# A change to a kernel

A Trainium2 kernel in raw Bass. Each change is traced through the code before it is run; then its result is given, and at the end why.

## The inputs

From the reference program:

~~~python
kernel_name = 'mk_xattn_ffn_d1_seqx_r8_4426e5'
~~~

The reference program's inputs, by name, type and shape:

~~~text
x: float32 [64, 128, 128]
ctx_1024: float32 [64, 120, 128]
mask_BxS2_bf0: bool [64, 120]
L0_xattn_Wq: float32 [128, 128]
L0_xattn_bq: float32 [128]
L0_xattn_Wk: float32 [128, 128]
L0_xattn_bk: float32 [128]
L0_xattn_Wv: float32 [128, 128]
L0_xattn_bv: float32 [128]
L0_xattn_Wo: float32 [128, 128]
L0_xattn_bo: float32 [128]
L0_ffn_Wr: float32 [8, 128]
L0_ffn_W1: float32 [8, 128, 512]
L0_ffn_b1: float32 [8, 512]
L0_ffn_W2: float32 [8, 512, 128]
L0_ffn_b2: float32 [8, 128]
~~~

## The kernel

This version passes the check below. Parts that the changes do not touch are left out, as marked.

~~~python
from contextlib import ExitStack
import concourse.bass as bass
from concourse import mybir
F32 = mybir.dt.float32
F32R = mybir.dt.float32r
U32 = mybir.dt.uint32
I32 = mybir.dt.int32
BF16 = mybir.dt.bfloat16
ALU = mybir.AluOpType
ACT = mybir.ActivationFunctionType
AX = mybir.AxisListType
P = 128
MASKED = -float(2**100)
EPS = 1e-5
class At:
    def __init__(self, pair, parity):
        self.pair, self.parity = pair, parity
# ... lines 18 to 20 left out
    def count(self, each, more=0):
        return self.pair * (2 * each) + (self.parity * each + more)
    def uses(self, each, more=0):
        return self.pair * each + (each + more)
def moe_attention(nc, x, ctx, mask, Wq, bq, Wk, bk, Wv, bv, Wo, bo, Wr, W1, b1, W2, b2, out):
    B, S, D = x.shape
    KL = ctx.shape[1]
    E, _, HID = W1.shape
# ... lines 29 to 35 stand in the diff
    NTOK = B * S
    TN = TB // P
    NT = (2 * NTOK + E * (TB - 1)) // TB
    REGION = NTOK + TB
    SPARE = E * REGION
# ... lines 41 to 44 left out
    N2 = 2 * S
    K2 = 2 * KL
    KW = 256
    with ExitStack() as st:
        sb = lambda name, shape, dt=F32: st.enter_context(nc.sbuf_tensor(name, shape, dt))
        sem = lambda name: st.enter_context(nc.semaphore(name))
        two = lambda name: [sem(f"{name}{k}") for k in range(2)]
        xres = sb("xres", [P, B, D])
        x2s = sb("x2s", [P, N2])
        ctxin = [sb(f"ctxin{k}", [KL, 2, D]) for k in range(2)]
        xn = [sb(f"xn{k}", [P, 2, D]) for k in range(2)]
        rows = [sb(f"rows{k}", [P, 2, 2, ROW]) for k in range(2)]
# ... lines 57 to 67 stand in the diff
        pt_all = [sb(f"pt{k}", [P, J, S]) for k in range(NP)]
        pt = [p[0:KL] for p in pt_all]
        mx = sb("mx", [P, 2, G, J])
        negm = [sb(f"negm{k}", [J * G * 2, 2, S], F32R) for k in range(2)]
        ots = [sb(f"ots{k}", [P, G, S]) for k in range(2)]
# ... lines 73 to 92 stand in the diff
        ident = sb("ident", [P, P])
        wrT = sb("wrT", [P, E])
        wrraw = sb("wrraw", [E, D])
# ... lines 96 to 113 left out
        before = sb("before", [P, E], BF16)
# ... lines 115 to 143 left out
        b1tile = [sb(f"b1tile{k}", [P, HC]) for k in range(2)]
        b2tile = [sb(f"b2tile{k}", [P, 1]) for k in range(2)]
        idt = [sb(f"idt{k}", [P, TN], I32) for k in range(2)]
        idn = [sb(f"idn{k}", [P, TN], I32) for k in range(2)]
# ... lines 148 to 157 stand in the diff
        NY = 4
        wflat = flat(wsp, "p k w n").bitcast(F32).rearrange("p (k b d) -> p k b d", k=NY, b=TN)
        yin = [pt_all, [wflat[:, k] for k in range(NY)]]
        bank = [st.enter_context(nc.psum_tensor(f"bank{k}", [P, 512], F32)) for k in range(8)]
        wide = bank[0:3]
        scores = bank[3:5]
        heads = bank[5]
        small = bank[6:8]
        ysum = (bank[5], bank[7])
# ... lines 167 to 181 stand in the diff
        ot_taken, ott_full, rc_done, on_done = sem("ot_taken"), sem("ott_full"), sem("rc_done"), sem("on_done")
        ont_full, ont_taken, wo_full, x1_done = sem("ont_full"), sem("ont_taken"), sem("wo_full"), sem("x1_done")
        x2t_full, x2t_taken, rl_full, rl_taken = sem("x2t_full"), sem("x2t_taken"), sem("rl_full"), sem("rl_taken")
        top_max, top_sub, top_exp, top_chain, routed = (sem(k) for k in ("top_max", "top_sub", "top_exp", "top_chain", "routed"))
        pos_full, pos_taken, pos_chain, pos_done, hot_done, kept = (
            sem(k) for k in ("pos_full", "pos_taken", "pos_chain", "pos_done", "hot_done", "kept"))
        scat, rows2, ids_done = two("scat"), sem("rows2"), sem("ids_done")
        zrow_done, spare_done, b_in = sem("zrow_done"), sem("spare_done"), sem("b_in")
        wraw_in, wsplit, wsave = sem("wraw_in"), sem("wsplit"), sem("wsave")
        cnt_full, tables, tail_done = sem("cnt_full"), sem("tables"), sem("tail_done")
        x_tile, w1_tile, w2_tile, y_out = two("x_tile"), two("w1_tile"), two("w2_tile"), two("y_out")
        xt_full, xt_hi, xt_lo, id_done, idn_done = (sem(k) for k in ("xt_full", "xt_hi", "xt_lo", "id_done", "idn_done"))
        h_full, h_hi, h_val, h_lo = sem("h_full"), sem("h_hi"), sem("h_val"), sem("h_lo")
# ... lines 195 to 199 left out
        maskd = nc.dram_tensor("maskd", (B, KL), F32R, kind="Internal").ap()
# ... lines 201 to 218 left out
        def alone(eng, semaphore, value):
            if not isinstance(value, int):
                value = eng.to_reg(value)
                eng.wait_ge(ident_done, 2)
            eng.wait_ge(semaphore, value)
# ... lines 224 to 227 left out
        def exists(s, back):
            return s is None or 0 <= s + back < NCH
        block = st.enter_context(nc.Block())
        @block.sync
        def _(sp):
            def load_x(c):
                sp.dma_start(xres[:, bass.ds(c.count(2), 2), :],
                             x[bass.ds(c.count(2), 2), :, :].rearrange("b s d -> s b d")).then_inc(x_in[c.parity], 16)
            load_x(At(0, 0))
# ... lines 237 to 243 stand in the diff
            sp.dma_start(braw[E * HC:E * HC + E, :], b2).then_inc(b_in, 16)
            sp.dma_start(bvb[:, :], bv.rearrange("(a n) -> a n", a=1).to_broadcast([P, D])).then_inc(w_in2, 16)
            sp.dma_start(bob[:, :], bo.rearrange("(a n) -> a n", a=1).to_broadcast([P, D])).then_inc(w_in2, 16)
            def load_ctx(c):
                sp.dma_start(ctxin[c.parity][:, :, :],
                             ctx[bass.ds(c.count(2), 2), :, :].rearrange("b s d -> s b d")).then_inc(ctx_in[c.parity], 16)
# ... lines 250 to 253 left out
            sp.dma_start(maskd.bitcast(F32), maskf[:, :].bitcast(F32)).then_inc(mask_dram, 16)
            sp.wait_ge(mask_dram, 16)
            sp.wait_ge(zrow_done, 2)
            sp.dma_start(xd[SPARE:SPARE + TB, :].rearrange("(p n) w -> p n w", p=P), zrows[:, :, :]).then_inc(spare_done, 16)
            def slot(s, n):
                if n in WSLOTS:
                    e = WSLOTS[n]
                    if e >= 1:
                        sp.wait_ge(wsplit, 2 * e)
# ... lines 263 to 276 stand in the diff
                    load_x(s + 4)
# ... lines 278 to 300 stand in the diff
            slots(sp, slot)
            sp.wait_ge(tables, 1)
            for e in range(E):
                row = sp.value_load(tab_t[0:1, e:e + 1], min_val=0, max_val=SPARE - TB)
                sp.dma_start(xd[bass.ds(row, TB), :].rearrange("(p n) w -> p n w", p=P), zrows[:, :, :]).then_inc(tail_done, 16)
# ... lines 306 to 312 left out
            def step(t, n):
                ahead = range(0, 4) if n == -1 else (3,)
                for d in ahead:
                    if has(n, d - 1):
                        em = expert(t + (d - 1))
                    if has(n, d):
                        f = t + d
                        e = expert(f)
                        row = sp.value_load(tab_r[0:1, bass.ds(f.count(1), 1)], min_val=0, max_val=SPARE)
# ... lines 322 to 348 left out
            def load_y(k, q):
                for i in range(2):
                    sp.dma_start(yin[i][k][:, :, :],
                                 yd[bass.ds(q * TB + i * NTOK, TB), :].rearrange("(b t) d -> t b d", t=P)).then_inc(y_in[k], 16)
# ... lines 353 to 359 left out
        def _(pool):
            g = nc.gpsimd
            g.memset(ident[:, :], 0.0).then_inc(ident_done, 1)
            pool.wait_ge(ident_done, 1)
# ... lines 364 to 371 stand in the diff
            for k in range(2):
                g.memset(vs[k][:, :, :, DH:DH + 1], 1.0).then_inc(vs_zero, 1)
# ... lines 374 to 379 left out
            g.memset(zrows[:, :, D:D + 1].bitcast(I32), NOWHERE).then_inc(zrow_done, 1)
            for k in range(2):
                g.memset(rows[k][:, :, :, D:ROW], 0.0).then_inc(kept, 1)
# ... lines 383 to 388 left out
            def slot(s, n):
                if exists(n, 2):
# ... lines 391 to 394 left out
                    for b in range(2):
                        xb = xres[:, bass.ds(c.count(2, b), 1), :]
                        last = g.tensor_tensor(xb, xb, bob[:, :].rearrange("p (a d) -> p a d", a=1), ALU.add)
                    last.then_inc(xbo_done, 1)
                if exists(n, 2):
# ... lines 400 to 406 stand in the diff
                if n in WSLOTS:
                    e = WSLOTS[n]
# ... lines 409 to 411 left out
                    g.tensor_scalar(wsp[:, 0], hid[:], 1.0, 0.0, ALU.mult, ALU.add).then_inc(wsplit, 1)
                    pool.wait_ge(wsplit, 2 * e + 1)
                    g.tensor_tensor(wsp[:, 1], hid[:], wsp[:, 0], ALU.subtract).then_inc(wsplit, 1)
                if exists(n, -1):
# ... lines 416 to 418 left out
                    g.tensor_scalar(rw[:, :, 1, 0:D], rw[:, :, 0, 0:D], 1.0, 0.0, ALU.mult, ALU.add).then_inc(rows2, 1)
# ... lines 420 to 459 left out
        def _(dve):
            v = nc.vector
            chain = [0]
            def link(ins):
                chain[0] += 1
                ins.then_inc(dve_chain, 1)
                dve.wait_ge(dve_chain, chain[0])
            def put(ins):
                chain[0] += 1
                ins.then_inc(dve_chain, 1)
            def settle():
                dve.wait_ge(dve_chain, chain[0])
            def normalise(m, first):
                s, k = m
                src = small[0][:, :].rearrange("p (h r) -> p h r", h=H)
# ... lines 475 to 481 left out
                v.tensor_tensor(on[:], src[:, :, 0:DH],
                                rden[:].rearrange("p g (j a) -> p (g j) a", a=1).to_broadcast([P, H, DH]),
                                ALU.mult).then_inc(on_done, 1)
            def residual(m):
# ... lines 486 to 488 left out
                xb = xres[:, bass.ds(s.count(2, k), 1), :].rearrange("p a d -> p (a d)")
                v.tensor_tensor(xb, small[1][:, 0:D], xb, ALU.add).then_inc(x1_done, 1)
            def slot(s, n):
# ... lines 492 to 514 stand in the diff
                        return
# ... lines 516 to 530 left out
                def route(k):
                    if not exists(n, -2):
                        return
                    if k == 0:
                        dve.wait_ge(rl_taken, r.count(1, 1))
                        v.tensor_copy(pick[:, :].rearrange("p (b k) -> p b k", b=2), tidx[:, :, 0:2]).then_inc(top_chain, 1)
                    elif k == 1:
                        dve.wait_ge(top_exp, r.count(1, 1))
                        v.tensor_reduce(tsum[:, :], tope[:], op=ALU.add, axis=AX.X).then_inc(top_chain, 1)
                    elif k == 2:
                        dve.wait_ge(top_chain, r.count(6, 2))
                        v.reciprocal(tinv[:, :], tsum[:, :]).then_inc(top_chain, 1)
                    elif k == 3:
                        if exists(n, -3):
                            dve.wait_ge(pos_done, r.count(1))
                        for b in range(2):
                            last = v.tensor_tensor(hot[:, b], pick[:, 2 * b:2 * b + 2].rearrange("p (k a) -> p k a", a=1).to_broadcast([P, 2, E]),
                                                   eidx[:].rearrange("p (a e) -> p a e", a=1).to_broadcast([P, 2, E]), ALU.is_equal)
                        last.then_inc(top_chain, 1)
                    elif k == 4:
                        dve.wait_ge(top_chain, r.count(6, 4))
                        v.tensor_tensor(rows[r.parity][:, :, :, D + 1], tope[:, :, 0:2],
                                        tinv[:].rearrange("p (b a) -> p b a", a=1).to_broadcast([P, 2, 2]),
                                        ALU.mult).then_inc(routed, 1)
                        if exists(n, -3):
                            dve.wait_ge(pos_chain, r.count(3))
                        v.tensor_tensor(taken[:], hot[:, :, 0, :], hot[:, :, 1, :], ALU.add).then_inc(top_chain, 1)
                    else:
                        dve.wait_ge(top_chain, r.count(6, 5))
                        v.tensor_tensor(taken2[:, :], taken[:, 0, :], taken[:, 1, :], ALU.add).then_inc(top_chain, 1)
# ... lines 561 to 592 left out
                def norm_x1():
                    if exists(n, -1):
# ... lines 595 to 598 left out
                        if exists(n, -3):
                            dve.wait_ge(scat[m.parity], m.uses(64, -64))
                        for b in range(2):
                            last = v.tensor_scalar(rows[m.parity][:, b:b + 1, 0, 0:D], xres[:, bass.ds(m.count(2, b), 1), :],
                                                   mv[:, 2 + b, 0:1], ys[1][:, 2 + b:3 + b], ALU.subtract, ALU.mult)
                        last.then_inc(ln2_done, 1)
# ... lines 605 to 616 stand in the diff
                    residual((s, -1))
                route(4)
                todo = []
                if exists(n, 3):
                    f = s + 3
                    dve.wait_ge(x_in[f.parity], f.uses(16))
# ... lines 623 to 634 left out
                route(5)
                if todo:
                    alone(dve, ln_chain, (s + 3).count(LN, 1))
# ... lines 638 to 656 stand in the diff
                        newton(2 * u + 3)
# ... lines 658 to 673 left out
                if exists(n, -1):
# ... lines 675 to 685 left out
                    v.tensor_tensor(topd[:], top[:], top[:, :, 0:1].to_broadcast([P, 2, E]), ALU.subtract).then_inc(top_sub, 1)
# ... lines 687 to 694 stand in the diff
            link(v.memset(stats[:], 1.0))
            dve.wait_ge(ident_done, 2)
# ... lines 697 to 725 stand in the diff
            dve.wait_ge(bo_done, 3)
# ... lines 727 to 741 stand in the diff
            v.tensor_copy(wrT[:, :], small[0][:, 0:E]).then_inc(prep, 1)
            dve.wait_ge(kept, 9)
            put(v.tensor_copy(tri[:, :], trif[:, :]))
# ... lines 745 to 793 left out
            def combine(k, it):
                q = it * NY + k
                dve.wait_ge(y_in[k], it * 32 + 32)
                for i, done in enumerate((fin_a, fin_b)):
# ... lines 798 to 800 left out
                    v.tensor_tensor(xb, yin[i][k][:, :, :], xb, ALU.add).then_inc(done, 1)
            with dve.Fori(0, NQ // NY) as it:
                for k in range(NY):
                    combine(k, it)
# ... lines 805 to 827 stand in the diff
                    if t >= NP or n != 0:
                        act.wait_ge(pv_done, s.count(8, t - NP + 1))
                    a.activation(pt[t % NP][:].rearrange("p j q -> p (j q)"), scores[t % 2][0:KL, :], ACT.Exp,
# ... lines 831 to 839 stand in the diff
                    if t < 7:
# ... lines 841 to 850 stand in the diff
                        act.wait_ge(v_full, c.count(1, 1))
                        if n is None or n >= 1:
                            act.wait_ge(pv_done, s.count(8))
                        a.activation(vs[c.parity][:, :, :, 0:DH].rearrange("p b h d -> p (b h) d"),
                                     small[0][0:KL, 0:2 * D].rearrange("p (b h d) -> p (b h) d", b=2, h=H), ACT.Copy).then_inc(v_taken, 1)
                    if t == 2 and exists(n, 2):
                        f = s + 2
                        act.wait_ge(tx_full, f.count(1, 1))
                        if n is None or n >= 0:
                            act.wait_ge(hl_done, s.count(1, 1))
                            act.wait_ge(v_full, s.count(1, 1))
                        a.activation(xcT[f.parity][:, 0:N2 + K2], small[1][:, 0:N2 + K2], ACT.Copy).then_inc(tx_taken, 1)
# ... lines 863 to 893 left out
            def step(t, n):
# ... lines 895 to 897 left out
                for c in range(HC):
                    if has(n, 1):
                        if c == 0:
                            act.wait_ge(w1_tile[f.parity], f.uses(32))
                        bias = b1tile[f.parity][:, c:c + 1]
# ... lines 903 to 910 left out
            with act.Fori(0, NQ) as q:
                act.wait_ge(fin_b, q + 1)
                act.dma_start(out[bass.ds(q * TN, TN), :, :].rearrange("b s d -> s b d"),
                              xres[:, bass.ds(q * TN, TN), :]).then_inc(out_done, 16)
            act.wait_ge(out_done, 16 * NQ)
        @block.tensor
        def _(pe):
            t_ = nc.tensor
            pe.wait_ge(ident_done, 2)
            pe.wait_ge(w_in, 7 * 16)
            pe.wait_ge(b_in, 32)
            t_.transpose(small[0][:, 0:E], wrraw[:, :], ident[0:E, 0:E]).then_inc(wr_T, 1)
            nb = E * (HC + 1)
            t_.transpose(small[0][:, E:E + nb], braw[:, :], ident[0:nb, 0:nb]).then_inc(wr_T, 1)
            pe.wait_ge(w_in2, 32)
# ... lines 926 to 955 stand in the diff
                    pe.wait_ge(nm_split, 2)
                elif n != -1:
                    pe.wait_ge(on_done, (c + -1).count(2))
                for b in range(2):
                    last = t_.matmul(small[0][0:KL, b * D:(b + 1) * D],
                                     xcT[c.parity][:, N2 + b * KL:N2 + (b + 1) * KL], wraw[:, 2, :], start=True, stop=True)
                last.then_inc(v_full, 1)
# ... lines 963 to 967 left out
            def turn_on(s, k):
                pe.wait_ge(on_done, s.count(2, k + 1))
                t_.transpose(small[1][:, 0:S], on[:].rearrange("p h d -> p (h d)"), ident[:, :]).then_inc(ont_full, 1)
# ... lines 971 to 991 stand in the diff
                if g == 0 and not (n == 0 and b == 0):
                    pe.wait_ge(ot_taken, s.count(2, b))
                for j in range(J):
                    last = t_.matmul(heads[R * j:R * j + R, g * S:(g + 1) * S], vs[s.parity][:, b, G * g + j, :],
                                     pt[t % NP][:, j, :], start=True, stop=True, tile_position=(0, R * j))
# ... lines 997 to 1012 stand in the diff
                    turn_on(s, -1)
# ... lines 1014 to 1018 left out
                for t in range(8):
                    if exists(n, 0):
# ... lines 1021 to 1030 stand in the diff
                        pe.wait_ge(ctx_in[f.parity], f.uses(16))
                        if exists(n, -1):
# ... lines 1033 to 1035 left out
                        for b in range(2):
                            t_.transpose(small[1][:, b * S:(b + 1) * S], xn[f.parity][:, b, :], ident[:, :])
# ... lines 1038 to 1046 stand in the diff
                        else:
                            pe.wait_ge(x1_done, s.count(2, 0) if exists(n, -1) else 2 * NCH)
# ... lines 1049 to 1051 left out
                        for b in range(2):
                            dst = small[1][:, 16 + b * E:16 + (b + 1) * E]
# ... lines 1054 to 1070 left out
                    if exists(n, -1) and t == 6:
                        pe.wait_ge(ln2_done, s.count(1))
                        pe.wait_ge(on_done, s.count(2, 1 if exists(n, 0) else 0))
                        for b in range(2):
                            last = t_.transpose(small[0][:, b * S:(b + 1) * S], rows[1 - s.parity][:, b, 0, 0:D], ident[:, :])
                        last.then_inc(x2t_full, 1)
# ... lines 1077 to 1083 stand in the diff
                            pe.wait_ge(on_done, 1)
                        else:
                            pe.wait_ge(x2t_taken, s.count(1))
                        t_.transpose(small[0][0:J * G * 2, 0:S], mx[:].rearrange("p b g j -> p (b g j)"), ident[:, :]).then_inc(nm_full, 1)
# ... lines 1088 to 1169 left out
~~~

## The check

Each version is built for the chip and then run in the instruction-level simulator with its race detector on. The run must end, and the outputs must be finite and agree with the reference within bounds. A version can fail by a data race, a semaphore race, a deadlock, NaN or inf, wrong values, a read of memory that it has not written, or a refusal by the build. The simulator fills memory that was never written with NaN and refuses most reads of bytes that still belong to an earlier tile.

## Change 1, to the kernel above

~~~diff
--- before.py
+++ after.py
@@ -29,7 +29,9 @@
     H, DH = 16, 8
     G, J = 4, 4
     R = 32
-    HI2, MHI, MLO, MSK = 16, 24, 25, 26
+    MSK, MHI, MLO = 96, 100, 104
+    USED = 112
+    UNITS, PROJ = 9, 5
     NCH = B // 2
     HC = HID // P
     TB = 512
@@ -57,11 +59,9 @@
         xcT = [sb(f"xcT{k}", [P, N2 + KW]) for k in range(2)]
         xcTh = [sb(f"xcTh{k}", [P, N2 + KW], F32R) for k in range(2)]
         xcTl = [sb(f"xcTl{k}", [P, N2 + KW], F32R) for k in range(2)]
-        part = [sb(f"part{k}", [P, 2 * N2], F32R) for k in range(2)]
-        qs = [sb(f"qs{k}", [P, 2, G, S], F32R) for k in range(2)]
-        ks = [sb(f"ks{k}", [P, G, K2], F32R) for k in range(2)]
-        qb = [sb(f"qb{k}", [P, 2, G, J, S], F32R) for k in range(2)]
-        kb = [sb(f"kb{k}", [P, G, J, K2], F32R) for k in range(2)]
+        comp = sb("comp", [P, 4, KW], F32R)
+        dense = [sb(f"dense{k}", [P, G, 2, KW], F32R) for k in range(2)]
+        blk = [sb(f"blk{k}", [P, G, J, 2, KW], F32R) for k in range(2)]
         vs_all = [sb(f"vs{k}", [P, 2, H, R]) for k in range(2)]
         vs = [v[0:KL] for v in vs_all]
         NP = 4
@@ -73,20 +73,15 @@
         rden = sb("rden", [P, G, J])
         on = sb("on", [P, H, DH])
         onT = sb("onT", [P, S])
-        wq3 = [sb(f"wq{k}", [P, G, J, R], F32R) for k in ("hi", "lo")]
-        wk3 = [sb(f"wk{k}", [P, G, J, R], F32R) for k in ("hi", "lo")]
-        wst = [o[:].rearrange("p g (j r) -> p g j r", j=J) for o in ots]
+        wq2 = [sb(f"wq{k}", [P, D], F32R) for k in ("hi", "lo")]
+        wk2 = [sb(f"wk{k}", [P, D], F32R) for k in ("hi", "lo")]
         wraw = sb("wraw", [P, 4, D])
-        brow = sb("brow", [3, 2, D])
-        bst = [p[0:3].rearrange("p g (j r) -> p g j r", j=J) for p in pt_all]
-        augw = part[0][0:3, :].rearrange("p (g j r) -> p g j r", g=G, j=J)
-        aug = [sb(f"aug{k}", [P, G, J, R], F32R) for k in "qk"]
-        augx = [sb(f"augx{k}", [P, KW], F32R) for k in range(2)]
+        brow = sb("brow", [2, 2, D])
+        augw = sb("augw", [2, D], F32R)
+        aug = [sb(f"aug{k}", [P, D], F32R) for k in "qk"]
         ones2 = sb("ones2", [P, N2], F32R)
         masku = sb("masku", [B, KL], mask.dtype)
         maskf = sb("maskf", [B, KL], F32R)
-        keep = sb("keep", [3, 1])
-        rowsel = [sb(f"rowsel{k}", [P, 1]) for k in "qk"]
         bvb = sb("bvb", [P, D])
         bvT = sb("bvT", [P, P])
         bob = sb("bob", [P, D])
@@ -148,10 +143,10 @@
         sht = [sb(f"sht{k}", [P, TN]) for k in range(2)]
         shn = [sb(f"shn{k}", [P, TN]) for k in range(2)]
         flat = lambda t, spec: t[:].rearrange(f"{spec} -> p ({spec[2:]})")
-        kflat = [flat(kb[k], "p g j n") for k in range(2)]
+        kflat = [blk[k][:].rearrange("p g j w n -> p (g j w n)") for k in range(2)]
         wtile = [kflat[k][:, 0:4 * HID].rearrange("p (k w n) -> p k w n", k=2, w=2) for k in range(2)]
         xTh, xTl = ([kflat[k][:, 4 * HID + i * TB:4 * HID + (i + 1) * TB] for k in range(2)] for i in range(2))
-        hhl = flat(qb[0], "p b g j q").rearrange("p (k c t) -> p k c t", k=2, c=HC)
+        hhl = kflat[0][:, 4 * HID + 2 * TB:4 * HID + 2 * TB + 2 * HC * TB].rearrange("p (k c t) -> p k c t", k=2, c=HC)
         xrow = [rows[k][:].rearrange("p a b w -> p (a b) w") for k in range(2)]
         yT = flat(ots[0], "p g q")
         yrow = [vs_all[0][:, k].rearrange("p h r -> p (h r)").rearrange("p (n d) -> p n d", n=TN) for k in range(2)]
@@ -167,15 +162,15 @@
         w_in, w_in2 = sem("w_in"), sem("w_in2")
         x_in, ctx_in = two("x_in"), two("ctx_in")
         mask_in, mask_f, mask_dram = sem("mask_in"), sem("mask_f"), sem("mask_dram")
-        mask_row = two("mask_row")
         ident_done, pool_done, bo_done = sem("ident_done"), sem("pool_done"), sem("bo_done")
-        wst_zero, wst_done, wst_hi, vs_zero = sem("wst_zero"), sem("wst_done"), sem("wst_hi"), sem("vs_zero")
+        wst_hi, vs_zero = sem("wst_hi"), sem("vs_zero")
         prep = sem("prep")
         wr_T, prep2 = sem("wr_T"), sem("prep2")
         lnx_done, ln2_done, ln_chain, dve_chain = sem("lnx_done"), sem("ln2_done"), sem("ln_chain"), sem("dve_chain")
         tx_full, tx_taken, hi_done, hl_done, xbo_done = (sem(k) for k in ("tx_full", "tx_taken", "hi_done", "hl_done", "xbo_done"))
-        w_full, w_part, w_free = sem("w_full"), sem("w_part"), sem("w_free")
-        qblk, kblk, mrow = two("qblk"), two("kblk"), two("mrow")
+        w_full, w_free = sem("w_full"), sem("w_free")
+        comp_hi, comp_lo, drow_set = sem("comp_hi"), sem("comp_lo"), sem("drow_set")
+        drow, blks, mrow = two("drow"), two("blks"), two("mrow")
         v_full, v_taken = sem("v_full"), sem("v_taken")
         mx_done, nm_full, nm_split = sem("mx_done"), sem("nm_full"), sem("nm_split")
         b_full, exp_done, pv_done = sem("b_full"), sem("exp_done"), sem("pv_done")
@@ -237,7 +232,7 @@
             for k, w in enumerate((Wq, Wk, Wv, Wo)):
                 sp.dma_start(wraw[:, k, :], w).then_inc(w_in, 16)
             for k, b in enumerate((bq, bk)):
-                sp.dma_start(brow[:, k, :], b.rearrange("(a n) -> a n", a=1).to_broadcast([3, D])).then_inc(w_in, 16)
+                sp.dma_start(brow[:, k, :], b.rearrange("(a n) -> a n", a=1).to_broadcast([2, D])).then_inc(w_in, 16)
             sp.dma_start(wrraw[:, :], Wr).then_inc(w_in, 16)
             sp.dma_start(masku[:, :], mask).then_inc(mask_in, 16)
             sp.dma_start(braw[0:E * HC, :], b1.rearrange("e (c p) -> (e c) p", p=P)).then_inc(b_in, 16)
@@ -263,14 +258,6 @@
                     sp.dma_start(hid[:, 0, :], W1[e]).then_inc(wraw_in, 16)
                     sp.dma_start(hid[:, 1, :].rearrange("p (c n) -> p c n", c=HC),
                                  W2[e].rearrange("(c p) n -> p c n", p=P)).then_inc(wraw_in, 16)
-                if exists(n, 2):
-                    c = s + 2
-                    if n is None or n >= 0:
-                        sp.wait_ge(w_full, s.count(12, 4))
-                    if n is not None and n < 0:
-                        sp.wait_ge(prep, 1)
-                    sp.dma_start(augx[c.parity][2:3, 0:K2].bitcast(F32).rearrange("a (b k) -> a b k", b=2),
-                                 maskd.bitcast(F32)[bass.ds(c.count(2), 2), :].rearrange("(a b) k -> a b k", a=1)).then_inc(mask_row[c.parity], 16)
                 if exists(n, 4):
                     if exists(n, 2):
                         sp.wait_ge(lnx_done, s.count(1, 3))
@@ -278,23 +265,34 @@
                 if exists(n, 3) and (n is None or n >= -1):
                     sp.wait_ge(tx_full, s.count(1, 2))
                     load_ctx(s + 3)
+                if exists(n, 2):
+                    c = s + 2
+                    k = c.parity
+                    if n is None or n >= 0:
+                        sp.wait_ge(b_full, s.count(8, 8))
+                    else:
+                        sp.wait_ge(drow_set, 4)
+                    sp.dma_start(dense[k][MSK:MSK + J, :, 1, 0:K2].bitcast(F32),
+                                 maskd.bitcast(F32)[bass.ds(c.count(2), 2), :].rearrange("(a c b) k -> a c (b k)", a=1, c=1)
+                                 .to_broadcast([J, G, K2])).then_inc(drow[k], 16)
+                    sp.wait_ge(comp_lo, c.count(1, 1))
+                    for part, src in enumerate((comp[:, 1:4:2, :], comp[:, 1:3, :], comp[:, 0:4:3, :])):
+                        for g in range(G):
+                            sp.dma_start(dense[k][R * part:R * part + R, g].bitcast(F32),
+                                         src[R * g:R * g + R].bitcast(F32)).then_inc(drow[k], 16)
+                    sp.wait_ge(drow[k], c.uses(16 * (1 + 3 * G)))
+                    if n is not None and n < 0:
+                        sp.wait_ge(pool_done, 2)
+                    for j in range(J):
+                        sp.dma_start(blk[k][j:USED:J, :, j].bitcast(F32).rearrange("p g w n -> p g (w n)"),
+                                     dense[k][j:USED:J].bitcast(F32).rearrange("p g w n -> p g (w n)")).then_inc(blks[k], 16)
                 if exists(n, 1):
                     c = s + 1
-                    for ready, dense, blocks, done in ((2, ks, kb, kblk), (4, qs, qb, qblk)):
-                        sp.wait_ge(w_free, c.count(12, ready))
-                        if n is not None and n < 1:
-                            sp.wait_ge(pool_done, 4)
-                        for j in range(J):
-                            src, dst = (x[c.parity][R * j:R * j + R] for x in (dense, blocks))
-                            if blocks is qb:
-                                src, dst = src.rearrange("p b g q -> p (b g) q"), dst.rearrange("p b g j q -> p (b g) j q")
-                            sp.dma_start(dst[:, :, j, :].bitcast(F32), src.bitcast(F32)).then_inc(done[c.parity], 16)
                     sp.wait_ge(nm_split, c.count(2, 2))
-                    sp.wait_ge(qblk[c.parity], c.uses(64))
-                    for half in range(2):
-                        row = MHI + half
-                        sp.dma_start(qb[c.parity][row:row + 1].rearrange("a b g j q -> a (b g j) q").bitcast(F32),
-                                     negm[c.parity][:, half, :].bitcast(F32)).then_inc(mrow[c.parity], 16)
+                    for half, row in enumerate((MHI, MLO)):
+                        for b in range(2):
+                            sp.dma_start(blk[c.parity][row:row + 1, :, :, 0, b * S:(b + 1) * S].bitcast(F32).rearrange("a g j q -> a (g j) q"),
+                                         negm[c.parity][b * G * J:(b + 1) * G * J, half, :].bitcast(F32)).then_inc(mrow[c.parity], 16)
                 if n in WSLOTS:
                     sp.wait_ge(wsplit, 2 * (WSLOTS[n] + 1))
                     sp.dma_start(wd[WSLOTS[n]].bitcast(F32), wsp[:].rearrange("p k w n -> p (k w n)").bitcast(F32)).then_inc(wsave, 16)
@@ -364,8 +362,7 @@
             g.affine_select(out=ident[:, :], in_=ident[:, :], compare_op=ALU.not_equal, fill=1.0, base=0,
                             pattern=[[-1, P]], channel_multiplier=1).then_inc(ident_done, 1)
             for k in range(2):
-                g.memset(kb[k][:, :, :, :].bitcast(F32), 0.0).then_inc(pool_done, 1)
-                g.memset(qb[k][:].bitcast(F32), 0.0).then_inc(pool_done, 1)
+                g.memset(blk[k][:].bitcast(F32), 0.0).then_inc(pool_done, 1)
             for k in range(2):
                 g.memset(vs[k][:], 0.0).then_inc(vs_zero, 1)
             pool.wait_ge(vs_zero, 2)
@@ -400,7 +397,7 @@
                     k = c.parity
                     pool.wait_ge(tx_taken, c.count(1, 1))
                     if n is None or n >= 0:
-                        alone(pool, w_full, s.count(12, 4))
+                        alone(pool, w_full, s.count(UNITS, 1))
                     g.tensor_scalar(xcTh[k][:, :], xcT[k][:, :], 1.0, 0.0, ALU.mult, ALU.add).then_inc(hi_done, 1)
                     alone(pool, hi_done, c.count(1, 1))
                     g.tensor_tensor(xcTl[k][:, :], xcT[k][:, :], xcTh[k][:, :], ALU.subtract).then_inc(hl_done, 1)
@@ -492,23 +489,18 @@
                 c = s + 1
                 k = c.parity
                 LN = 14
-                if exists(n, 1) and (n is None or n >= 1):
-                    dve.wait_ge(b_full, s.count(8))
-                    dve.wait_ge(pv_done, s.count(8))
-                def unsplit(u):
-                    dve.wait_ge(w_part, c.count(4, u + 1))
-                    gs = slice(2 * (u % 2), 2 * (u % 2) + 2)
-                    if u < 2:
-                        views = ks[k][:, gs, :], *(w[:, 0:2 * KW].rearrange("p (g n) -> p g n", g=2)[:, :, 0:K2]
-                                                   for w in (wide[u % 3], part[u % 2]))
-                    else:
-                        views = qs[k][:, :, gs, :], *(w[:, 0:2 * N2].rearrange("p (g b q) -> p b g q", g=2, b=2)
-                                                      for w in (wide[u % 3], part[u % 2]))
-                    v.tensor_tensor(*views, ALU.subtract).then_inc(w_free, 1)
+                def lower_qk():
+                    if not exists(n, 2):
+                        return
+                    f = s + 2
+                    dve.wait_ge(comp_hi, f.count(1, 1))
+                    v.tensor_tensor(comp[:, 0:4:2, :], wide[PROJ % 3][:, :].rearrange("p (w n) -> p w n", w=2),
+                                    comp[:, 1:4:2, :], ALU.subtract).then_inc(comp_lo, 1)
                 def best(u):
                     b, gg = divmod(u, G)
-                    dve.wait_ge(w_full, c.count(12, 5 + u))
-                    v.tensor_reduce(mx[:, b, gg, :], wide[(4 + u) % 3][:, 0:J * KL].rearrange("p (j k) -> p j k", j=J),
+                    i = u + (u >= PROJ)
+                    dve.wait_ge(w_full, c.count(UNITS, u + 2 + (u >= PROJ and exists(n, 2))))
+                    v.tensor_reduce(mx[:, b, gg, :], wide[i % 3][:, 0:J * KL].rearrange("p (j k) -> p j k", j=J),
                                     op=ALU.max, axis=AX.X).then_inc(w_free, 1)
                 def newton(k):
                     if not todo:
@@ -605,12 +597,7 @@
                 if exists(n, -1):
                     normalise((s, -1), False)
                 route(0)
-                if exists(n, 1):
-                    unsplit(0)
-                    route(1)
-                    unsplit(1)
-                else:
-                    route(1)
+                route(1)
                 route(2)
                 route(3)
                 if exists(n, -1):
@@ -638,19 +625,17 @@
                     for b, src in todo:
                         last = v.bn_aggr(mv[:, b, :], stats[:, b, :])
                     last.then_inc(ln_chain, 1)
-                if exists(n, 1):
-                    unsplit(2)
                 if todo:
                     dve.wait_ge(ln_chain, (s + 3).count(LN, 2))
                     v.tensor_scalar(ve[:, :], mv[:, :, 1], EPS, None, ALU.add).then_inc(ln_chain, 1)
-                if exists(n, 1):
-                    unsplit(3)
                 newton(0)
                 newton(1)
                 newton(2)
                 if exists(n, 1) and (n is None or n >= 0):
                     dve.wait_ge(nm_full, c.count(1))
                 for u in range(8):
+                    if u == PROJ:
+                        lower_qk()
                     if exists(n, 1):
                         best(u)
                     if u < 4:
@@ -687,8 +672,6 @@
                 position(2)
                 norm_x()
                 position(3)
-            v.memset(wst[0][:], 0.0)
-            v.memset(wst[1][:], 0.0).then_inc(wst_zero, 1)
             put(v.memset(mv[:], 1.0))
             for k in range(2):
                 put(v.memset(xcT[k][:, N2 + K2:N2 + KW], 0.0))
@@ -697,29 +680,18 @@
             slot(At(-2, 1), -3)
             dve.wait_ge(mask_in, 16)
             v.tensor_copy(maskf[:, :], masku[:, :]).then_inc(mask_f, 1)
-            for k in range(4):
-                put(v.memset(bst[k][:], 0.0))
             put(v.memset(ones2[:].bitcast(F32), 0.0))
             for k in range(2):
-                put(v.memset(augx[k][:].bitcast(F32), 0.0))
                 put(v.memset(aug[k][:].bitcast(F32), 0.0))
             settle()
             put(v.memset(ones2[0:2, :].bitcast(F32), 1.0))
             for k in range(2):
-                put(v.memset(augx[k][0:3, :].bitcast(F32), 1.0))
-            put(v.memset(bst[2][:, :, :, MSK:MSK + 1], MASKED))
-            put(v.memset(bst[0][:, :, :, MSK:MSK + 1], 1.0))
-            put(v.memset(bst[1][:, :, :, MHI:MLO + 1], 1.0))
-            dve.wait_ge(ident_done, 2)
-            idv = ident[:, :].rearrange("p (j r) -> p j r", j=J)
-            for k, r0 in ((0, 16), (1, 8)):
-                put(v.tensor_reduce(rowsel[k][:, :], idv[:, :, r0:r0 + 8], op=ALU.add, axis=AX.XY))
+                put(v.memset(dense[k][MSK:P, :, 0].bitcast(F32), 0.0))
+                v.memset(dense[k][MSK:P, :, 1].bitcast(F32), 1.0).then_inc(drow_set, 1)
+            settle()
+            for k in range(2):
+                v.memset(dense[k][MSK:MSK + J, :, 0].bitcast(F32), MASKED).then_inc(drow_set, 1)
             dve.wait_ge(w_in, 7 * 16)
-            link(v.tensor_scalar(keep[:, :], ident[0:3, 2:3], -1.0, 1.0, ALU.mult, ALU.add))
-            for k in range(2):
-                bsrc = brow[:, k, :].rearrange("a (g j d) -> a (g j) d", g=G, j=J)
-                for c in range(3):
-                    put(v.tensor_copy(bst[k][:].rearrange("a g j r -> a (g j) r")[:, :, 8 * c:8 * c + 8], bsrc))
             dve.wait_ge(bo_done, 1)
             v.tensor_copy(bvT[:, :], bank[3][:, 0:P]).then_inc(bo_done, 1)
             dve.wait_ge(w_in2, 32)
@@ -727,15 +699,15 @@
             v.tensor_tensor(bob[:, :], bank[4][:, 0:D], bob[:, :], ALU.add).then_inc(bo_done, 1)
             settle()
             for k in range(2):
-                link(v.tensor_scalar(bst[k][:], bst[k][:], keep[:, 0:1], None, ALU.mult))
-                if k == 1:
-                    link(v.scalar_tensor_tensor(bst[3][:], bst[2][:], ident[0:3, 2:3], bst[1][:], ALU.mult, ALU.add))
-                src = bst[3] if k == 1 else bst[0]
-                link(v.tensor_scalar(augw[:], src[:], ident[0:3, 1:2], None, ALU.mult))
-                link(v.tensor_tensor(aug[k][0:3], src[:], augw[:], ALU.subtract))
-            for k, halves in enumerate((wk3, wq3)):
+                src = brow[:, k, :].rearrange("a (g j d) -> a g d j", g=G, j=J)
+                shaped = lambda t: t.rearrange("a (g d j) -> a g d j", g=G, j=J)
+                link(v.tensor_scalar(shaped(augw[:, :]), src, ident[0:2, 1:2], None, ALU.mult))
+                link(v.tensor_tensor(shaped(aug[k][0:2, :]), src, shaped(augw[:, :]), ALU.subtract))
+            for k, (raw, halves) in enumerate(((1, wk2), (0, wq2))):
                 dve.wait_ge(wst_hi, k + 1)
-                put(v.tensor_tensor(halves[1][:], wst[k][:], halves[0][:], ALU.subtract))
+                src = wraw[:, raw, :].rearrange("p (g j d) -> p g d j", g=G, j=J)
+                hi, lo = (w[:, :].rearrange("p (g d j) -> p g d j", g=G, j=J) for w in halves)
+                put(v.tensor_tensor(lo, src, hi, ALU.subtract))
             dve.wait_ge(wr_T, 2)
             put(v.tensor_copy(bsb[:, :, 0:HC], small[0][:, E:E + E * HC].rearrange("p (e c) -> p e c", e=E)))
             put(v.tensor_copy(bsb[:, :, HC:HC + 1], small[0][:, E + E * HC:2 * E + E * HC].rearrange("p (e a) -> p e a", a=1)))
@@ -805,23 +777,18 @@
         @block.scalar
         def _(act):
             a = nc.scalar
-            act.wait_ge(wst_zero, 1)
             act.wait_ge(w_in, 7 * 16)
-            for k, (raw, halves) in enumerate(((1, wk3), (0, wq3))):
-                wsrc = wraw[:, raw, :].rearrange("p (h d) -> p h d", h=H)
-                for c in range(3):
-                    a.activation(wst[k][:].rearrange("p g j r -> p (g j) r")[:, :, 8 * c:8 * c + 8], wsrc, ACT.Copy).then_inc(wst_done, 1)
-                act.wait_ge(wst_done, 3 * k + 3)
-                a.activation(halves[0][:], wst[k][:], ACT.Copy).then_inc(wst_hi, 1)
-            def halve(c, u, n):
-                if n == -1 and u == 0:
-                    act.wait_ge(prep, 1)
-                act.wait_ge(w_full, c.count(12, u + 1))
-                if u >= 2:
-                    act.wait_ge(w_free, c.count(12, u - 1))
-                width, used = ((KW, K2), (N2, N2))[u // 2]
-                dst, src = (w[:, 0:2 * width].rearrange("p (g n) -> p g n", g=2)[:, :, 0:used] for w in (part[u % 2], wide[u % 3]))
-                a.activation(dst, src, ACT.Identity, scale=rowsel[1 - u // 2][:, 0:1]).then_inc(w_part, 1)
+            for raw, halves in ((1, wk2), (0, wq2)):
+                a.activation(halves[0][:, :].rearrange("p (g d j) -> p g d j", g=G, j=J),
+                             wraw[:, raw, :].rearrange("p (g j d) -> p g d j", g=G, j=J), ACT.Copy).then_inc(wst_hi, 1)
+            def upper_qk(s, n):
+                f = s + 2
+                if n == -2:
+                    act.wait_ge(w_full, 1)
+                else:
+                    act.wait_ge(w_full, (s + 1).count(UNITS, PROJ + 2))
+                    act.wait_ge(drow[1 - f.parity], (s + 1).uses(16 * (1 + 3 * G)))
+                a.activation(comp[:, 1:4:2, :], wide[PROJ % 3][:, :].rearrange("p (w n) -> p w n", w=2), ACT.Copy).then_inc(comp_hi, 1)
             def exponentials(s, t, n):
                 if exists(n, 0):
                     act.wait_ge(b_full, s.count(8, t + 1))
@@ -831,9 +798,6 @@
                                  scale=SCALE).then_inc(exp_done, 1)
             def slot(s, n):
                 c = s + 1
-                if exists(n, 1):
-                    halve(c, 0, n)
-                    halve(c, 1, n)
                 if exists(n, -1):
                     take_on(s, -1)
                 for t in range(8):
@@ -841,10 +805,10 @@
                         exponentials(s, t, n)
                     if t == 6:
                         exponentials(s, 7, n)
-                    if t in (1, 2) and exists(n, 1):
-                        halve(c, t + 1, n)
                     if t == 4 and exists(n, 0):
                         take_heads(s, 0, n)
+                    if t == 4 and exists(n, 2):
+                        upper_qk(s, n)
                     if t == 2 and exists(n, 1):
                         if n == -1:
                             act.wait_ge(vs_zero, 4)
@@ -926,30 +890,32 @@
             t_.transpose(bank[3][:, 0:P], bvb[:, :], ident[:, :]).then_inc(bo_done, 1)
             pe.wait_ge(bo_done, 2)
             t_.matmul(bank[4][:, 0:D], bvT[:, :], wraw[:, 3, :], start=True, stop=True).then_inc(bo_done, 1)
-            def project(c, u, n):
-                k = c.parity
-                halves, cols, am = (((wk3, slice(N2, N2 + KW), aug[1]), (wq3, slice(0, N2), aug[0]))[u // 2])
-                width = (KW, N2)[u // 2]
-                if n == -1 and u == 0:
+            def unit_free(s, i, n):
+                if i >= 3:
+                    if i - 3 != PROJ:
+                        pe.wait_ge(w_free, (s + 1).count(2 * G, i - 2 - (i - 3 > PROJ)))
+                    elif exists(n, 2):
+                        pe.wait_ge(comp_lo, s.count(1, 3))
+                    else:
+                        pe.wait_ge(w_free, (s + 1).count(2 * G, i - 5))
+                elif n != -1:
+                    pe.wait_ge(w_free, s.count(2 * G, i + 6))
+                elif i == PROJ % 3:
+                    pe.wait_ge(comp_lo, 1)
+            def project(s, n):
+                f = s + 2
+                k = f.parity
+                if n == -2:
                     pe.wait_ge(prep, 1)
-                if n != -1:
-                    pe.wait_ge(w_free, c.count(12, u - 2))
-                elif u == 3:
-                    pe.wait_ge(w_free, 1)
-                if u == 0:
-                    pe.wait_ge(hl_done, c.count(1, 1))
-                    pe.wait_ge(mask_row[k], c.uses(16))
-                for gg in range(2):
-                    g = 2 * (u % 2) + gg
-                    dst = wide[u % 3][:, gg * width:(gg + 1) * width]
-                    hi, lo = (w[:, g].rearrange("p j r -> p (j r)") for w in halves)
-                    t_.matmul(dst, hi, xcTh[k][:, cols], start=True, stop=False)
-                    t_.matmul(dst, hi, xcTl[k][:, cols], start=False, stop=False)
-                    t_.matmul(dst, lo, xcTh[k][:, cols], start=False, stop=False)
-                    if u < 2:
-                        last = t_.matmul(dst, am[:, g].rearrange("p j r -> p (j r)"), augx[k][:, :], start=False, stop=True)
-                    else:
-                        last = t_.matmul(dst, am[:, g].rearrange("p j r -> p (j r)"), ones2[:, :], start=False, stop=True)
+                else:
+                    unit_free(s, PROJ, n)
+                pe.wait_ge(hl_done, f.count(1, 1))
+                for (hi, lo), cols, bias in ((wq2, slice(0, N2), aug[0]), (wk2, slice(N2, N2 + KW), aug[1])):
+                    dst = wide[PROJ % 3][:, cols]
+                    t_.matmul(dst, hi[:, :], xcTh[k][:, cols], start=True, stop=False)
+                    t_.matmul(dst, hi[:, :], xcTl[k][:, cols], start=False, stop=False)
+                    t_.matmul(dst, lo[:, :], xcTh[k][:, cols], start=False, stop=False)
+                    last = t_.matmul(dst, bias[:, :], ones2[:, :], start=False, stop=True)
                 last.then_inc(w_full, 1)
             def values(c, n):
                 if n == 0:
@@ -971,21 +937,23 @@
             def project_out(s, k):
                 pe.wait_ge(ont_taken, s.count(2, k + 1))
                 t_.matmul(small[1][:, 0:D], onT[:, :], wraw[:, 3, :], start=True, stop=True).then_inc(wo_full, 1)
-            def by_query(c, u, n):
+            def by_query(s, u, n):
+                c = s + 1
                 b, g = divmod(u, G)
+                i = u + (u >= PROJ)
                 if u == 0:
-                    pe.wait_ge(kblk[c.parity], c.uses(64))
-                pe.wait_ge(w_free, c.count(12, 4 + max(u - 2, 0)))
-                t_.matmul(wide[(4 + u) % 3][:, 0:J * KL].rearrange("p (j k) -> p j k", j=J), qs[c.parity][:, b, g, :],
-                          kb[c.parity][:, g, :, b * KL:(b + 1) * KL], start=True, stop=True).then_inc(w_full, 1)
+                    pe.wait_ge(blks[c.parity], c.uses(64))
+                unit_free(s, i, n)
+                t_.matmul(wide[i % 3][:, 0:J * KL].rearrange("p (j k) -> p j k", j=J), dense[c.parity][:, g, 0, b * S:(b + 1) * S],
+                          blk[c.parity][:, g, :, 1, b * KL:(b + 1) * KL], start=True, stop=True).then_inc(w_full, 1)
             def by_key(s, t, n):
                 b, g = divmod(t, G)
                 if t == 0:
-                    pe.wait_ge(mrow[s.parity], s.uses(32))
+                    pe.wait_ge(mrow[s.parity], s.uses(64))
                 if n != 0 or t >= 2:
                     pe.wait_ge(exp_done, s.count(8, t - 1))
-                t_.matmul(scores[t % 2][0:KL, :].rearrange("p (j q) -> p j q", j=J), ks[s.parity][:, g, b * KL:(b + 1) * KL],
-                          qb[s.parity][:, b, g, :, :], start=True, stop=True).then_inc(b_full, 1)
+                t_.matmul(scores[t % 2][0:KL, :].rearrange("p (j q) -> p j q", j=J), dense[s.parity][:, g, 1, b * KL:(b + 1) * KL],
+                          blk[s.parity][:, g, :, 0, b * S:(b + 1) * S], start=True, stop=True).then_inc(b_full, 1)
             def weigh(s, t, n):
                 b, g = divmod(t, G)
                 pe.wait_ge(exp_done, s.count(8, t + 1))
@@ -997,16 +965,12 @@
                 last.then_inc(pv_done, 1)
             def slot(s, n):
                 c = s + 1
-                if exists(n, 1):
-                    project(c, 0, n)
                 if exists(n, -1):
                     if n == NCH:
                         pe.wait_ge(x2t_taken, NCH - 1)
                     else:
                         pe.wait_ge(nm_split, s.count(2, 2))
                     turn_heads(s, -1)
-                if exists(n, 1):
-                    project(c, 1, n)
                 if exists(n, -1):
                     if exists(n, -2):
                         pe.wait_ge(rl_taken, s.count(1, -1))
@@ -1021,10 +985,8 @@
                         weigh(s, t, n)
                         if t < 6:
                             by_key(s, t + 2, n)
-                    if exists(n, 1) and t in (0, 1):
-                        project(c, t + 2, n)
-                        if t == 1:
-                            values(c, n)
+                    if exists(n, 1) and t == 1:
+                        values(c, n)
                     if exists(n, 2) and t == 1:
                         f = s + 2
                         pe.wait_ge(lnx_done, f.count(1, 1))
@@ -1038,9 +1000,11 @@
                         for b in range(2):
                             last = t_.transpose(small[1][:, N2 + b * KL:N2 + (b + 1) * KL], ctxin[f.parity][:, b, :], ident[0:KL, 0:KL])
                         last.then_inc(tx_full, 1)
-                    if exists(n, 1) and 2 <= t < 6:
-                        by_query(c, 2 * t - 4, n)
-                        by_query(c, 2 * t - 3, n)
+                    if exists(n, 1) and t >= 2:
+                        for u in ((0, 1), (2, 3), (4,), (5, 6), (7,), ())[t - 2]:
+                            by_query(s, u, n)
+                    if exists(n, 2) and t == 4:
+                        project(s, n)
                     if exists(n, -2) and t == 2:
                         if exists(n, 2):
                             pe.wait_ge(tx_taken, s.count(1, 3))
@@ -1077,7 +1041,7 @@
                     if exists(n, 0) and t == 6:
                         project_out(s, 0)
                     if exists(n, 1) and t == 7:
-                        pe.wait_ge(w_free, c.count(12, 12))
+                        pe.wait_ge(w_free, c.count(8, 8))
                         if n == -1:
                             pe.wait_ge(v_taken, 1)
                         elif n == 0:
~~~

### Trace

1. Hunks in order.
- Constants: MSK, MHI, MLO become 96, 100, 104; USED=112, UNITS=9, PROJ=5.
- Buffers: `part`, `qs`, `ks`, `qb`, `kb` go; `comp`, `dense[2]`, `blk[2]` come.
- Weights: `wq2`, `wk2`, `augw`, and `aug` as [P, D] in (g d j) column order; `wst`, `bst`, `augx`, `keep`, `rowsel` go.
- MoE aliases: `kflat` over `blk`, `hhl` moved inside `kflat[0]`.
- Semaphores: `comp_hi`, `comp_lo`, `drow_set`, `drow`, `blks` replace the mask, part and block ones.
- SP: 2-row bias load; mask, comp→dense and dense→blk copies for s+2; negm rows in four DMAs.
- Pool: one memset per `blk`; wait `w_full` at 9s+1.
- DVE: `unsplit` replaced by `lower_qk`; `best` recounted; setup rewritten.
- ACT: `halve` replaced by `upper_qk` at t==4.
- PE: one `project` for s+2, nine units over `wide[0:3]`, `by_query` and `by_key` with K=128, nm transpose after `w_free` 8.

2. Space. The old `hhl` view of `qb[0]` (4096 elements) gives HC=4, HID=512 with TB=512, S=128. The old `kflat` held 4*512+1024=3072 elements inside 16*K2, so K2≥192. Added bytes: 4096+16384+65536+2048+512+1024=89600. Removed, with K2 at its least, 192: part 4096, qs 8192, qb 32768, weights 8192, aug 4096, augx 2048, ks and kb 160*192=30720, together 90112, and the few bytes of `keep` and `rowsel`. No growth. The new `kflat` needs 2048+1024+4096=7168 of 8192 elements, so `hhl` fits and overlaps nothing in it.

3. Algebra of comp. ACT writes slots 1 and 3 (q hi, k hi); DVE writes slots 0 and 2 as wide minus hi (q lo, k lo). The three parts take slots (1,3), (1,2), (0,3): hi·hi, hi·lo, lo·hi in both product directions. Projection row is g*32+d*4+j, so dense row p belongs to head p%4, which matches `blk[k][j:USED:J, :, j]`, 28 rows for each j, last row 111 for j=3.

4. Constant rows. Side 0 of rows 96..127 is 0, side 1 is 1; then side 0 of 96..99 is MASKED and side 1 of 96..99 takes the mask. Each j gets exactly one mask row. Could ones at 100..111 spoil `by_query`? Its stationary side 0 is zero there. In `by_key`, side 1 is 1 at 100 and 104, and blk side 0 there receives negm for every (g,j); rows 101..103 and 105..111 hold zero copies, and 112..127 hold the Pool memset. Stale negm from an earlier chunk sits in side 0 at j=1..3, but `by_query` reads only side 1, and the new negm overwrites it before `by_key`. The sums are right.

5. First writes. Mask DMA waits `drow_set` 4: two side-1 memsets plus two MASKED memsets, the latter after `settle()` covers the zeros. The blk copies at n<0 also wait `pool_done` 2. PE reaches both through `blks` ≥ 64. The removed `ident_done` wait in DVE setup has another before slot -3 (`link(v.memset(stats[:], 1.0))` then `dve.wait_ge(ident_done, 2)`), so reading `ident[0:2, 1:2]` is safe.

6. Bias and weights. Row 1 of `augw` is rounded b and row 0 is 0; `aug` = b − augw gives rounded b in row 0 and the remainder in row 1. `ones2` rows 0:2 are 1, with width N2=KW=256. ACT fills wk2 hi and then wq2 hi; DVE waits `wst_hi` 1, 2 and subtracts in the same order. Views have three free dims, like the old qs subtraction. The lo writes precede the `prep` increment on DVE, and `project` at n==-2 waits `prep`.

7. `w_full` values. Slot -2: project gives 1. Slot -1: u=0..4 give 2..6, project 7, u=5..7 give 8..10. `best` waits c.count(9,u+2) for u<5: 2..6; for u=5: 8. ACT waits (s+1).count(9,7)=7. Middle slot s=3: base 37; u=0 gives 38=9*4+2. Last, s=NCH-2: no project, so u=5 waits u+2, and 8 increments follow. Pool at s=0 waits 1, exactly project(0); at s=1 it waits 10, the end of slot -1 and after project(1). Every value meets its producer.

8. `unit_free`. Banks are i%3 with nine units, so alignment holds across slots. i=3 waits best 1; i=4, 2; i=5 (project), 3; i=6, 4; i=7, 5. i=8 follows project in bank 2 and waits comp_lo s+3, the count after chunk s+2. Without project it waits 3, which is unit 2. i=0..2 in a later slot wait s.count(8,6..8), the previous slot's last three units. At n=-1 i=2 waits comp_lo 1, the read of project(0). DVE takes `comp_hi` before reading bank 2, so ACT and DVE do not collide there. The k group starts after the q group has finished; the Trainium skill on PSUM says `first_mm` clears bits, not data, so the q columns stay.

9. `comp` is single. Can ACT overwrite slots that DMAs still read? It waits `drow[1-f.parity]` at (s+1).uses(208): 13 DMAs of 16. At n=-1 that is 208. DVE writes slots 0 and 2 only after `comp_hi`, hence after that wait too. Both waits ask for the full total, as the skill's DMA page requires.

10. `dense` and `blk` reuse. SP waits b_full s.count(8,8), all `by_key` of the same-parity chunk; by_query of it came earlier on PE, whose matmuls complete in program order by the skill's TensorE page. The earlier blk copy's reads ended before `blks`, which PE waited for. Negm rows: nm_split follows best, which follows `by_query`, which waits `blks`, so the copy cannot land over negm. `mrow` gets 4*16=64, as `by_key` waits.

11. Removed waits. DVE's b_full and pv_done waits stood before `unsplit`. Could negm or mx rely on them? PE `by_key` waited mrow, then issued later by_query, and DVE sees those through w_full; mx is still held by nm_full. `values` reads xcT of c without a local wait, but PE's project(c) one slot earlier waited hl_done, which follows tx_taken. The old `ots` and `pt` zeroing served only the setup views: heads covers R=32 columns of vs for each j, zeros included.

12. Deadlock. Slot -2: SP has issued x(2), then waits comp_lo 1. DVE needs x(1), issued by SP ahead of its slots. PE transposes at t=1, ACT copies at t=2, Pool splits, PE projects at t=4, ACT takes upper at t=4, DVE lower at u=5. No arm needs SP. Slot s: comp_hi needs project, which needs w_free 3 from best(2), before lower_qk. PE u=7 at t=6 needs comp_lo, which needs ACT t=4 only. ACT's drow wait is met by SP slot s-1, before its nm_split wait. SP's b_full wait needs PE up to t=5, and units 6 and 7 there need best 4 and 5, ahead of lower_qk. Some DVE and Pool lines between these points are left out, so a hidden wait there cannot be excluded.

13. Operands. The mask source [1,1,K2] broadcasts to [4,G,K2]; partition steps of 4 stand in dim 0 of DMAs only; `lower_qk` has one PSUM input; the wide outputs are 384 or 512 columns. Negm sources are 16 partitions into a (g j) run of 16, which merges evenly. The MoE aliases are used after the slots; their guards are mostly left out.

14. No fault was found. The riskiest new access is ACT rewriting the single `comp` while the dense DMAs may still read it; `act.wait_ge(drow[1 - f.parity], (s + 1).uses(16 * (1 + 3 * G)))` closes it. What remains is a cycle or race through unprinted lines. The forecast is a pass.

Verdict before the run: it passes the check (chance of passing: 80 in 100).

### Result

The version passed the check.

## Why change 1 passed

A near version deadlocked:

~~~text
DeadlockException: Deadlock detected!
simulate(): machine quiescent with 35 timeline(s) still parked — deadlock:
  core 0 I-133: parked on SemWait { wait: SyncWait { sync_type: semaphore, id: 142, ant_name: Some("b_full"), wait_mode: sem_ge_imm, wait_value: Some(8), wait_reg: None }, receive_overhead_ns: 0 }
  core 0 I-1371: parked on SemWait { wait: SyncWait { sync_type: semaphore, id: 117, ant_name: Some("lnx_done"), wait_mode: sem_ge_imm, wait_value: Some(4), wait_reg: None }, receive_overhead_ns: 35 }
[cut]
~~~

From that version to this one:

~~~diff
--- before.py
+++ after.py
@@ -806,8 +806,8 @@
                     if t == 6:
                         exponentials(s, 7, n)
+                    if t == 4 and exists(n, 0):
+                        take_heads(s, 0, n)
                     if t == 4 and exists(n, 2):
                         upper_qk(s, n)
-                    if t == 4 and exists(n, 0):
-                        take_heads(s, 0, n)
                     if t == 2 and exists(n, 1):
                         if n == -1:
~~~

The risky point is ACT at t == 4, where `upper_qk` was added beside `take_heads(s, 0, n)`.

In the near version `upper_qk` came first. For n >= -1 it runs `act.wait_ge(w_full, (s + 1).count(UNITS, PROJ + 2))`, which only `project(s, n)` meets. PE issues that at t == 4 after `weigh(s, 4, n)`. There g == 0 and b == 1, so `pe.wait_ge(ot_taken, s.count(2, b))` needs this chunk's first `ot_taken`. By its place and name `take_heads(s, 0, n)` gives it (its body is left out), and it stood behind `upper_qk` on the same engine. ACT and PE wait for each other.

The message fits slot 0. `by_key` is issued before `weigh` reaches t == 4 only up to t = 5, so `b_full` stays at 6, and the parked wait for 8 is likely SP's `sp.wait_ge(b_full, s.count(8, 8))`. The printed part of the message names no engine. The parked `lnx_done` 4 is likely downstream; its engine cannot be told.

With `take_heads` first, `ot_taken` is raised without `project`; PE passes `weigh(s, 4, n)`, projects, and ACT proceeds. The rule comes from the code: an in-order engine must issue what its peer needs before it waits on that peer.

On a chip. No chip run of this version is shown, and a pass in the simulator leaves that open.

The trace in hindsight. The forecast was right, but step 12, which decided it, never tested the deciding cycle: `weigh(s, 4, n)`, `ot_taken` and `take_heads` are absent. It is also false in "needs ACT t=4 only": `comp_lo` also needs DVE, which runs `best(4)` before `lower_qk()`. Step 13 is false in "the wide outputs are 384 or 512 columns": each `project` matmul output is N2 or KW, 256 columns; 384 rests on an assumed KL of 96. The byte totals, 89600 and 90112, recount correctly under K2=192, with `keep` and `rowsel` left out of the second. The pass settles step 12's doubt about hidden waits, and step 13's unseen MoE guards, for the simulator only.

To carry over. When a new wait on PE is put into ACT's stream, list every wait PE meets before the awaited matmul, and check that ACT's part in meeting each one stands ahead of the new wait.
